# A change to a kernel

A Trainium2 kernel in raw Bass. Each change is traced through the code before it is run; then its result is given, and at the end why.

## The inputs

From the reference program:

~~~python
kernel_name = 'mk_sandwich_d1_jaxref_r8_a56e11'
_drawn_inputs = setup_inputs
def setup_inputs(seed: int=0):
    np.random.seed(seed)
    _w = jnp.asarray
    def _L0_attn_setup():
        import jax, jax.numpy as jnp
        import numpy as np
        DIM = 128
        BATCH = 4
        SEQ = 512
        key = jax.random.key(seed)
        ks = jax.random.split(key, 5)
        s = 1.0 / np.sqrt(DIM)
        x = jax.random.normal(ks[0], (BATCH, SEQ, DIM), dtype=jnp.float32)
        W_in = jax.random.uniform(ks[1], (DIM, DIM), jnp.float32, -s, s)
        b_in = jax.random.uniform(ks[2], (DIM,), jnp.float32, -s, s)
        W_out = jax.random.uniform(ks[3], (DIM, DIM), jnp.float32, -s, s)
        b_out = jax.random.uniform(ks[4], (DIM,), jnp.float32, -s, s)
        decay = jnp.float32(0.25)
        mix = jnp.float32(0.5)
        return {'x': x, 'W_in': W_in, 'b_in': b_in, 'W_out': W_out, 'b_out': b_out, 'decay': decay, 'mix': mix}
    _L0_attn_in = _L0_attn_setup()
    def _L0_ffn_setup():
        import jax, jax.numpy as jnp
        import numpy as np
        E = 8
        TOPK = 2
        D = 128
        F = 512
        B, S = (2, 64)
        def _gmm(x, W, expert_onehot):
            return jnp.einsum('te,td,edf->tf', expert_onehot, x, W)
        key = jax.random.key(seed)
        k1, k2, k3, k4, k5 = jax.random.split(key, 5)
        scale_d = 1.0 / np.sqrt(D)
        scale_f = 1.0 / np.sqrt(F)
        return {'inputs': jax.random.normal(k1, (B, S, D), jnp.float32), 'gate_kernel': jax.random.normal(k2, (D, E), jnp.float32) * scale_d, 'w0': jax.random.normal(k3, (E, D, F), jnp.float32) * scale_d, 'w1': jax.random.normal(k4, (E, D, F), jnp.float32) * scale_d, 'wo': jax.random.normal(k5, (E, F, D), jnp.float32) * scale_f}
    _L0_ffn_in = _L0_ffn_setup()
    _d = {'L0_attn_x': _L0_attn_in['x'], 'L0_attn_W_in': _L0_attn_in['W_in'], 'L0_attn_b_in': _L0_attn_in['b_in'], 'L0_attn_W_out': _L0_attn_in['W_out'], 'L0_attn_b_out': _L0_attn_in['b_out'], 'L0_attn_decay': _L0_attn_in['decay'], 'L0_attn_mix': _L0_attn_in['mix'], 'L0_ffn_gate_kernel': _L0_ffn_in['gate_kernel'], 'L0_ffn_w0': _L0_ffn_in['w0'], 'L0_ffn_w1': _L0_ffn_in['w1'], 'L0_ffn_wo': _L0_ffn_in['wo']}
    _x0 = _d['L0_attn_x']
    _d['L0_attn_x'] = jax.random.normal(jax.random.fold_in(jax.random.key(seed), 1), (8, 512, 128), dtype=_x0.dtype)
    del _x0
    return _d
def setup_inputs(seed=0):
    import zlib
    import numpy as np
    out = dict(_drawn_inputs(seed))
    spreads = {}
    factors = {}
    for name, (base, spread) in spreads.items():
        noise = np.random.default_rng([zlib.crc32(name.encode()), seed]).standard_normal(out[name].shape)
        drawn = base * np.exp(spread * noise) if base else spread * noise
        out[name] = jnp.asarray(drawn.astype(out[name].dtype))
    for name, factor in factors.items():
        out[name] = (out[name] * factor).astype(out[name].dtype)
    return out
~~~

## The kernel

This version passes the check below. Parts that the changes do not touch are left out, as marked.

~~~python
from contextlib import ExitStack
import concourse.bass as bass
from concourse import mybir
F32 = mybir.dt.float32
F32R = mybir.dt.float32r
BF16 = mybir.dt.bfloat16
I32 = mybir.dt.int32
U32 = mybir.dt.uint32
ALU = mybir.AluOpType
ACT = mybir.ActivationFunctionType
AX = mybir.AxisListType
P = 128
B, S, D = 8, 512, 128
E, F, K = 8, 512, 2
T = B * S
G = S // P
FC = F // P
EPS = 1e-5
REGION = T + P
ROW = D + 2
UNROLL = 8
TILES = -(-(T * K // P + E - 1) // UNROLL) * UNROLL
SPARE = TILES - T * K // P
NO_PAIR = 2 * K * T
WCOLS = E * F
W_CHUNKS = WCOLS // D
BIAS_ROWS = 96
Y_SLOTS = 4
def sandwich_kernel(nc, x_in, w_in_in, b_in_in, w_out_in, b_out_in, decay_in, mix_in,
                    gate_in, w0_in, w1_in, wo_in, out):
    ctx = ExitStack()
    with ctx:
        def sb(name, shape, dt=F32):
            return ctx.enter_context(nc.sbuf_tensor("sb_" + name, shape, dt))
        def sem(name):
            return ctx.enter_context(nc.semaphore(name))
        def pair(name, shape, dt=F32):
            return [sb(f"{name}{n}", shape, dt) for n in range(2)]
        expert_rows = nc.dram_tensor("expert_rows", [E * REGION + SPARE * P, ROW], F32)
        pair_rows = nc.dram_tensor("pair_rows", [T * K, D], F32)
# ... lines 41 to 46 left out
        w_inT = sb("w_inT", [P, D])
        w_outT = sb("w_outT", [P, D])
# ... lines 49 to 54 left out
        b_parts = sb("b_parts", [BIAS_ROWS, D], BF16)
# ... lines 56 to 58 left out
        decay_row = sb("decay_row", [P, S])
        ident = sb("ident", [P, P])
        ones_f = sb("ones_f", [P, P])
        ones_b = sb("ones_b", [P, P], BF16)
        before_b = sb("before_b", [P, P], BF16)
        eps = sb("eps", [P, 1])
        expert_i = sb("expert_i", [P, E], I32)
        expert_f = sb("expert_f", [P, E])
        region_f = sb("region_f", [P, E])
        token2_i = sb("token2_i", [P, B * G], I32)
        token2_f = sb("token2_f", [P, B * G])
        tile_i = sb("tile_i", [P, TILES], I32)
        tile_f = sb("tile_f", [P, TILES])
# ... lines 72 to 78 left out
        mixed, hidden, xn1_flat, shifted = (early[:, n * S:(n + 1) * S] for n in range(4))
        xn1 = xn1_flat.rearrange("p (j d) -> p j d", j=G)
        states = sb("states", [P, S])
        normed2 = sb("normed2", [P, G, D])
        row = pair("row", [P, G, ROW])
        xn2T = sb("xn2T", [P, S])
# ... lines 85 to 92 left out
        logit_gap = sb("logit_gap", [P, B * G])
        weight = sb("weight", [P, K, B * G])
        denom = sb("denom", [P, B * G])
        weight0_square = sb("weight0_square", [P, B * G])
# ... lines 97 to 115 left out
        silu = [w_raw[:, n * F:(n + 1) * F] for n in (0, 1)]
# ... lines 117 to 120 left out
        moe, normed4 = ([w_raw[:, 2 * WCOLS + n * G * D:2 * WCOLS + (n + 1) * G * D].rearrange(
            "p (j d) -> p j d", j=G) for n in ns] for ns in ((4, 5), (6, 7)))
        scaled_var = pair("scaled_var", [P, G])
        inv4 = pair("inv4_", [P, G])
        stats4, mv4 = pair("stats4_", [P, G, 6]), pair("mv4_", [P, G, 2])
        sd4, rs4, nm4 = pair("sd4_", [P, G]), pair("rs4_", [P, G]), pair("nm4_", [P, G])
        bank = [ctx.enter_context(nc.psum_tensor(f"bank{n}", [P, 512], F32)) for n in range(8)]
        p_xn1T, p_hidden, p_attn, p_xn2T, p_gate, p_rank = bank[:6]
# ... lines 129 to 131 left out
        s_small, s_bias_in = sem("small_in"), sem("bias_in")
        s_w_in = [sem("w0_in"), sem("w1_in"), sem("wo_in")]
        s_w_hi, s_w01_lo, s_wo_lo = sem("w_hi"), sem("w0_w1_lo"), sem("wo_lo")
        s_pool_const, s_pool_step, s_const = sem("pool_const"), sem("pool_step"), sem("const")
        s_wT_ps, s_wT = sem("wT_ps"), sem("wT")
# ... lines 137 to 143 left out
        s_exp = sem("exp")
# ... lines 145 to 152 left out
        def wait(eng, s, value):
            if not (isinstance(value, int) and value <= 0):
                eng.wait_ge(s, value)
        def wait_apart(eng, s, value):
            eng.wait_ge(s, value).then_inc(s_apart, 1)
        def in_range(n, count):
            return not isinstance(n, int) or 0 <= n < count
        def rounds_of_a(eng, a_round):
            for i in (-1, 0, 1):
                a_round(i, i % 2)
            with eng.Fori(2, B - 3, 2) as i:
                for r in (0, 1):
                    a_round(i + r, r)
            for i in range(B - 2, B + 2):
                a_round(i, i % 2)
        def rounds_of_d(eng, a_round):
            for i in (0, 1, 2):
                a_round(i, i % 2)
            with eng.Fori(3, B - 2, 2) as i:
                for r in (0, 1):
                    a_round(i + r, 1 - r)
            for i in (B - 1, B):
                a_round(i, i % 2)
        def rounds_of_tiles(eng, a_round):
            for k in range(UNROLL):
                a_round(0, k)
            with eng.Fori(UNROLL, TILES - UNROLL + 1, UNROLL) as base:
                for r in range(UNROLL):
                    a_round(base, r)
            for k in range(3):
                a_round(TILES, k)
        def x_tile(b):
            return lambda j: x[:, bass.ds(b * G + j, 1), :].rearrange("p o d -> p (o d)")
        def tiles_of(t, b):
            return t[:, bass.ds(b * G, G)]
        def pad_experts(eng, first_expert):
            eng.wait_ge(s_b, 2)
            for e in range(first_expert, E, 2):
                first = eng.value_load(pad_start_i[0:1, e:e + 1], min_val=e * REGION,
                                       max_val=e * REGION + T)
                eng.dma_start(expert_rows[bass.ds(first, P), :], pad_row[:]).then_inc(s_pads, 16)
        block = ctx.enter_context(nc.Block())
        @block.sync
        def _(sp):
            tokens = x_in.rearrange("b (j p) d -> p (b j) d", p=P)
            sp.dma_start(x[:, 0:G], tokens[:, 0:G]).then_inc(s_x0, 16)
            sp.dma_start(gate[:], gate_in).then_inc(s_small, 16)
            sp.dma_start(b_rows[:], b_out_in.rearrange("(o n) -> o n", o=1).broadcast_to(
                [BIAS_ROWS, D])).then_inc(s_bias_in, 16)
            sp.dma_start(x[:, G:2 * G], tokens[:, G:2 * G]).then_inc(s_x1, 16)
            sp.dma_start(x[:, 2 * G:], tokens[:, 2 * G:]).then_inc(s_x2, 16)
            sp.wait_ge(s_small, 16 * 6)
            for n, w in enumerate((w0_in, w1_in)):
                sp.dma_start(w_raw[:, n * WCOLS:(n + 1) * WCOLS].rearrange(
                    "p (e f) -> p e f", e=E), w.rearrange("e d f -> d e f")
                             ).then_inc(s_w_in[n], 16)
            sp.dma_start(w_raw[:, 2 * WCOLS:].rearrange("p (e c n) -> p e c n", e=E, c=FC),
                         wo_in.rearrange("e (c p) n -> p e c n", p=P)).then_inc(s_w_in[2], 16)
            pad_experts(sp, 0)
            sp.wait_ge(s_table, 1)
            def first_row(t):
                return sp.value_load(tile_row_i[0:1, bass.ds(t, 1)], min_val=0,
                                     max_val=E * REGION + (SPARE - 1) * P)
            def load_tile(first, r):
                sp.dma_start(taken_rows[r][:],
                             expert_rows[bass.ds(first, P), :]).then_inc(s_rows_in[r], 16)
            ahead = [first_row(r) for r in range(4)]
            sp.wait_ge(s_pads, 16 * E)
            sp.wait_ge(s_sent[0], 16 * K * G * (B // 2))
            sp.wait_ge(s_sent[1], 16 * K * G * (B // 2) + 16 * SPARE)
            for r in range(UNROLL):
                load_tile(ahead[r] if r < len(ahead) else first_row(r), r)
            with sp.Fori(UNROLL, TILES - UNROLL + 1, UNROLL) as base:
                for r in range(UNROLL):
                    sp.wait_ge(c["y"], base + (r - UNROLL + 1))
                    load_tile(first_row(base + r), r)
            for n in range(Y_SLOTS):
                sp.wait_ge(s_y_sent[n], 16 * (TILES // Y_SLOTS))
            pairs = pair_rows[:].rearrange("(b j p k) d -> b p j k d", b=B, p=P, k=K)
            def load_pairs(b, par):
# ... lines 233 to 267 left out
            def a_round(i, par):
                b = i - 2
                if in_range(b, B):
                    wait_apart(pool, a["place"], b + 1)
                    for j in range(G):
                        for k in range(K):
                            pool.indirect_dma_start(
                                expert_rows[:, :],
                                bass.IndirectOffsetOnAxis(ap=place[par][:, k, j:j + 1], axis=0),
                                row[par][:, j, :], None).then_inc(s_sent[par], 16)
            rounds_of_a(pool, a_round)
            def c_round(base, r):
                t = base + (r - 3)
                if in_range(t, TILES):
                    slot = (r - 3) % Y_SLOTS
                    wait_apart(pool, c["y"], t + 1)
                    pool.indirect_dma_start(
                        pair_rows[:, :], bass.IndirectOffsetOnAxis(ap=y_pair[slot][:, 0:1], axis=0),
                        y_rows[slot][:], None, bounds_check=T * K - 1,
                        oob_is_err=False).then_inc(s_y_sent[slot], 16)
# ... lines 288 to 307 left out
        def _(act):
            for to, of in ((decay, decay_in), (mix, mix_in)):
                act.dma_start(to[:], of.rearrange("(o n) -> o n", o=1).broadcast_to(
                    [P, 1])).then_inc(s_small, 16)
            act.dma_start(w_in[:], w_in_in).then_inc(s_small, 16)
            act.dma_start(w_out[:], w_out_in).then_inc(s_small, 16)
            act.dma_start(b_in[:], b_in_in.rearrange("(p o) -> p o", o=1)).then_inc(s_small, 16)
            act.wait_ge(s_const, 1)
            def root(sd, mv, b, name_in, name_out):
                act.wait_ge(a[name_in], b + 1)
                act.activation(sd[:], mv[:, :, 1], ACT.Sqrt, bias=eps[:]).then_inc(a[name_out], 1)
            def normalise(to, of, rs, nm, s_done):
                for j in range(G):
                    last = act.activation(to(j), of(j), ACT.Identity, scale=rs[:, j:j + 1],
                                          bias=nm[:, j:j + 1])
                last.then_inc(s_done, 1)
            def a_round(i, par):
                now, one, two, nxt = i, i - 1, i - 2, i + 1
                p1 = 1 - par
                if in_range(two, B):
                    act.wait_ge(a["xn2T_ps"], two + 1)
                    act.activation(xn2T[:], p_xn2T[:], ACT.Copy).then_inc(a["xn2T"], 1)
                if in_range(one, B):
                    root(sd2[p1], mv2[p1], one, "mv2", "sd2")
                    act.wait_ge(a["nm2"], one + 1)
                    normalise(lambda j: normed2[:, j, :],
                              lambda j: p_attn[:, j * D:(j + 1) * D], rs2[p1], nm2[p1],
                              a["normed2"])
                if in_range(now, B):
                    act.wait_ge(a["hidden_ps"], now + 1)
                    act.activation(hidden, p_hidden[:], ACT.Relu,
                                   bias=b_in[:]).then_inc(a["hidden"], 1)
                if in_range(nxt, B):
                    root(sd1[p1], mv1[p1], nxt, "mv1", "sd1")
                    act.wait_ge(a["nm1"], nxt + 1)
                    normalise(lambda j: xn1[:, j, :], x_tile(nxt), rs1[p1], nm1[p1],
                              a["xn1"])
                if in_range(one, B):
                    root(sd3[p1], mv3[p1], one, "mv3", "sd3")
                if in_range(nxt, B):
                    if isinstance(nxt, int) and nxt == 0:
                        act.wait_ge(s_const, 2)
                    act.wait_ge(a["xn1T_ps"], nxt + 1)
                    act.activation(shifted[:, 1:S], p_xn1T[:, 0:S - 1], ACT.Copy,
                                   scale=one_minus_mix[:]).then_inc(a["shifted"], 1)
                if in_range(one, B):
                    if p1:
                        wait(act, s_sent[1], 8 * K * G * (one - 1) + 16 * SPARE)
                    else:
                        wait(act, s_sent[0], 8 * K * G * one)
                    act.wait_ge(a["nm3"], one + 1)
                    normalise(lambda j: row[p1][:, j, 0:D], x_tile(one), rs3[p1], nm3[p1],
                              a["xn2"])
                if isinstance(now, int) and now in (0, 1):
                    round_weights(now)
            def round_weights(n):
                part = slice(n * W_CHUNKS, (n + 1) * W_CHUNKS)
                act.wait_ge(s_w_in[n], 16)
                act.activation(w_parts[:, part, 0, :], w_raw_chunks[:, part],
                               ACT.Copy).then_inc(s_w_hi, 1)
            rounds_of_a(act, a_round)
            pad_experts(act, 1)
            round_weights(2)
            act.wait_ge(a["gap"], B)
            act.activation(weight[:, 1, :], logit_gap[:], ACT.Exp).then_inc(s_exp, 1)
            def c_round(base, r):
                t = base + r
                if in_range(t, TILES):
                    act.wait_ge(c["xeT_ps"], t + 1)
                    act.activation(x_hi[r % 2][:], p_xeT[:, 0:P], ACT.Copy).then_inc(c["x_hi"], 1)
                t = base + (r - 1)
                if in_range(t, TILES):
                    act.wait_ge(c["l1_ps"], t + 1)
                    act.activation(silu[(r - 1) % 2][:], p_l1[:],
                                   ACT.Silu).then_inc(c["silu"], 1)
                t = base + (r - 2)
                if in_range(t, TILES):
                    act.wait_ge(c["gatedT_ps"], t + 1)
                    act.activation(g_hi[r % 2][:], p_gatedT[:], ACT.Copy).then_inc(c["g_hi"], 1)
            rounds_of_tiles(act, c_round)
            def d_round(i, par):
                if in_range(i, B):
                    act.wait_ge(d["scaled"], i + 1)
                    act.activation(sd4[par][:], scaled_var[par][:], ACT.Sqrt,
                                   bias=eps[:]).then_inc(d["sd"], 1)
                b = i - 1
                if in_range(b, B):
                    wait(act, d["out"], b - 1)
                    act.wait_ge(d["nm"], b + 1)
                    normalise(lambda j: normed4[1 - par][:, j, :],
                              lambda j: moe[1 - par][:, j, :], rs4[1 - par], nm4[1 - par],
                              d["normed"])
            rounds_of_d(act, d_round)
        @block.vector
        def _(dve):
            dve.memset(eps[:], EPS)
            dve.memset(shifted[:, 0:1], 0.0)
            dve.memset(b_parts[:], 0.0)
            dve.memset(taken[0][:, G, :], 0.0).then_inc(s_const, 1)
            def constants():
                dve.wait_ge(s_pool_const, 1)
# ... lines 409 to 411 left out
                dve.tensor_copy(tile_f[:], tile_i[:])
                dve.wait_ge(s_small, 16 * 6)
                dve.tensor_scalar(one_minus_mix[:], mix[:], -1.0, 1.0, ALU.mult,
                                  ALU.add).then_inc(s_const, 1)
                dve.tensor_scalar(decay_row[:].rearrange("p (j n) -> p j n", j=G),
                                  ones_f[:, None, :].broadcast_to([P, G, P]), decay[:], None,
                                  ALU.mult)
                dve.wait_ge(s_wT_ps, 1)
                dve.tensor_copy(w_inT[:], p_hidden[:, 0:D])
                dve.tensor_copy(w_outT[:], p_hidden[:, D:2 * D]).then_inc(s_wT, 1)
                dve.wait_ge(s_bias_in, 16)
                dve.tensor_copy(b_part[0][:], b_rows[:]).then_inc(s_const, 1)
                dve.wait_ge(s_const, 3)
                dve.tensor_tensor(b_rest[:], b_rows[:], b_part[0][:],
                                  ALU.subtract).then_inc(s_const, 1)
                dve.wait_ge(s_const, 4)
                dve.tensor_copy(b_part[1][:], b_rest[:]).then_inc(s_const, 1)
                dve.wait_ge(s_const, 5)
                dve.tensor_tensor(b_rest2[:], b_rest[:], b_part[1][:],
                                  ALU.subtract).then_inc(s_const, 1)
                dve.wait_ge(s_const, 6)
                dve.tensor_copy(b_part[2][:], b_rest2[:]).then_inc(s_const, 1)
                dve.wait_ge(s_const, 7)
                for n in range(3):
                    last = dve.tensor_copy(b_parts[32 * n:32 * n + 1, :],
                                           b_part[n][32 * n:32 * n + 1, :])
                last.then_inc(s_const, 1)
            def stats(to, rows, s_stats):
                for j in range(G):
                    last = dve.bn_stats(to[:, j, :], rows(j))
                last.then_inc(s_stats, 1)
            def mean_var(mv, of, b, s_stats, s_mv):
                wait_apart(dve, s_stats, b + 1)
                for j in range(G):
                    last = dve.bn_aggr(mv[:, j, :], of[:, j, :])
                last.then_inc(s_mv, 1)
            def minus_mean_over_sd(nm, mv, rs, b, s_rs, s_nm):
                dve.wait_ge(s_rs, b + 1)
                dve.scalar_tensor_tensor(out=nm[:], in0=mv[:, :, 0], scalar=-1.0, in1=rs[:],
                                         op0=ALU.mult, op1=ALU.mult).then_inc(s_nm, 1)
            def a_round(i, par):
                now, one, two, nxt = i, i - 1, i - 2, i + 1
                p1 = 1 - par
                if in_range(one, B):
                    wait_apart(dve, a["attn_ps"], one + 1)
                    stats(stats2[p1], lambda j: p_attn[:, j * D:(j + 1) * D], a["stats2"])
                    mean_var(mv2[p1], stats2[p1], one, a["stats2"], a["mv2"])
                if in_range(now, B):
                    dve.wait_ge(a["shifted"], now + 1)
                    dve.scalar_tensor_tensor(out=mixed, in0=p_xn1T[:], scalar=mix[:],
                                             in1=shifted, op0=ALU.mult,
                                             op1=ALU.add).then_inc(a["mixed"], 1)
                if in_range(one, B):
                    dve.wait_ge(a["sd2"], one + 1)
                    dve.reciprocal(rs2[p1][:], sd2[p1][:]).then_inc(a["rs2"], 1)
                    minus_mean_over_sd(nm2[p1], mv2[p1], rs2[p1], one, a["rs2"], a["nm2"])
                if in_range(nxt, B):
                    if isinstance(nxt, int) and nxt <= 2:
                        dve.wait_ge((s_x0, s_x1, s_x2)[nxt], 16)
                    stats(stats1[p1], x_tile(nxt), a["stats1"])
                    mean_var(mv1[p1], stats1[p1], nxt, a["stats1"], a["mv1"])
                if in_range(two, B):
                    top_two(two, par)
                if in_range(one, B):
                    dve.wait_ge(a["normed2"], one + 1)
                    dve.tensor_tensor(tiles_of(x, one), tiles_of(x, one), normed2[:],
                                      ALU.add).then_inc(a["x1"], 1)
                if in_range(nxt, B):
                    dve.wait_ge(a["sd1"], nxt + 1)
                    dve.reciprocal(rs1[p1][:], sd1[p1][:]).then_inc(a["rs1"], 1)
                    minus_mean_over_sd(nm1[p1], mv1[p1], rs1[p1], nxt, a["rs1"], a["nm1"])
                    if isinstance(nxt, int) and nxt == 0:
                        constants()
                if in_range(one, B):
                    wait_apart(dve, a["x1"], one + 1)
                    stats(stats3[p1], x_tile(one), a["stats3"])
                    mean_var(mv3[p1], stats3[p1], one, a["stats3"], a["mv3"])
                if in_range(now, B):
                    dve.wait_ge(a["hidden"], now + 1)
                    dve.tensor_tensor_scan(states[:], decay_row[:], hidden, 0.0,
                                           ALU.mult, ALU.add).then_inc(a["states"], 1)
                if in_range(two, B):
                    choose(two, par)
                if in_range(one, B):
                    dve.wait_ge(a["sd3"], one + 1)
                    dve.reciprocal(rs3[p1][:], sd3[p1][:]).then_inc(a["rs3"], 1)
                    minus_mean_over_sd(nm3[p1], mv3[p1], rs3[p1], one, a["rs3"], a["nm3"])
                if in_range(two, B):
                    find_places(two, par)
            def top_two(b, par):
                wait_apart(dve, a["gate_ps"], b + 1)
                logits = p_gate[:, 0:G * E].rearrange("p (j e) -> p j e", j=G)
                for j in range(G):
                    last = dve.max(top8[par][:, j, :], logits[:, j, :])
                last.then_inc(a["top8"], 1)
                wait_apart(dve, a["top8"], b + 1)
                for j in range(G):
                    last = dve.max_index(choice8[par][:, j, :], top8[par][:, j, :],
                                         logits[:, j, :])
                last.then_inc(a["choice"], 1)
                dve.tensor_tensor(logit_gap[:, bass.ds(b * G, G)], top8[par][:, :, 1],
                                  top8[par][:, :, 0], ALU.subtract).then_inc(a["gap"], 1)
            def choose(b, par):
                dve.wait_ge(a["choice"], b + 1)
                dve.tensor_copy(choice_f[par][:],
                                choice8[par][:, :, 0:K].rearrange("p j k -> p k j")
                                ).then_inc(a["row_done"], 1)
                dve.wait_ge(a["row_done"], b + 1)
                dve.tensor_tensor(
                    onehot[par][:].rearrange("p k j e -> p (k j) e"),
                    expert_f[:, None, :].broadcast_to([P, K * G, E]),
                    choice_f[par][:].rearrange("p k j -> p (k j)")[:, :, None].broadcast_to(
                        [P, K * G, E]), ALU.is_equal).then_inc(a["onehot"], 1)
                dve.tensor_copy(row[par][:, :, D + 1], choice_f[par][:, 0, :])
                dve.tensor_copy(row[par][:, :, D], token2_f[:, bass.ds(b * G, G)])
                dve.wait_ge(a["onehot"], b + 1)
                dve.tensor_tensor(taken[par][:, 0:G, :], onehot[par][:, 0], onehot[par][:, 1],
                                  ALU.add).then_inc(a["taken"], 1)
                dve.wait_ge(a["taken"], b + 1)
                with nc.allow_low_precision("whole numbers up to 32"):
                    dve.tensor_reduce(taken[1 - par][:, G, :],
                                      taken[par][:].rearrange("p j e -> p e j"), axis=AX.X,
                                      op=ALU.add).then_inc(a["total"], 1)
            def find_places(b, par):
                dve.wait_ge(a["rank_ps"], b + 1)
                dve.tensor_tensor(rank_f[par][:],
                                  p_rank[:, 0:G * E].rearrange("p (j e) -> p j e", j=G),
                                  region_f[:, None, :].broadcast_to([P, G, E]),
                                  ALU.add).then_inc(a["rank"], 1)
                dve.wait_ge(a["rank"], b + 1)
                for k in range(K):
                    last = dve.tensor_tensor(place4[par][:, k], onehot[par][:, k], rank_f[par][:],
                                             ALU.mult)
                last.then_inc(a["place4"], 1)
                dve.wait_ge(a["place4"], b + 1)
                with nc.allow_low_precision("whole numbers below 2 ** 24"):
                    dve.tensor_reduce(place[par][:], place4[par][:], axis=AX.X,
                                      op=ALU.add).then_inc(a["place"], 1)
            rounds_of_a(dve, a_round)
            steps = [0]
            def step(ins):
                steps[0] += 1
                ins.then_inc(s_b, 1)
                dve.wait_ge(s_b, steps[0])
# ... lines 556 to 572 left out
            dve.scalar_tensor_tensor(out=tile_row_i[:], in0=tile_f[:], scalar=float(P),
                                     in1=tile_row[:], op0=ALU.mult,
                                     op1=ALU.add).then_inc(s_table, 1)
            dve.wait_ge(s_w_hi, 3)
            dve.tensor_tensor(w_parts[:, 2 * W_CHUNKS:, 1, :], w_raw_chunks[:, 2 * W_CHUNKS:],
                              w_parts[:, 2 * W_CHUNKS:, 0, :].bitcast(F32),
                              ALU.subtract).then_inc(s_wo_lo, 1)
            dve.wait_ge(s_exp, 1)
            step(dve.tensor_scalar(denom[:], weight[:, 1, :], 1.0, None, ALU.add))
            step(dve.reciprocal(weight[:, 0, :], denom[:]))
            step(dve.tensor_tensor(weight0_square[:], weight[:, 0, :], weight[:, 0, :], ALU.mult))
            def c_round(base, r):
                t = base + r
                if in_range(t, TILES):
                    dve.wait_ge(c["x_hi"], t + 1)
                    dve.tensor_tensor(x_lo[r % 2][:], p_xeT[:, 0:P], x_hi[r % 2][:].bitcast(F32),
                                      ALU.subtract).then_inc(c["x_lo"], 1)
                t = base + (r - 1)
                if in_range(t, TILES):
                    dve.wait_ge(c["silu"], t + 1)
                    dve.wait_ge(c["l2_ps"], t + 1)
                    dve.tensor_tensor(gated[(r - 1) % 2][:], p_l2[:], silu[(r - 1) % 2][:],
                                      ALU.mult).then_inc(c["gated"], 1)
                t = base + (r - 2)
                if in_range(t, TILES):
                    dve.wait_ge(c["g_hi"], t + 1)
                    dve.tensor_tensor(g_lo[r % 2][:], p_gatedT[:], g_hi[r % 2][:].bitcast(F32),
                                      ALU.subtract).then_inc(c["g_lo"], 1)
                t = base + (r - 3)
                if in_range(t, TILES):
                    slot = (r - 3) % Y_SLOTS
                    dve.wait_ge(c["y_ps"], t + 1)
                    wait(dve, s_y_sent[slot],
                         (16 // Y_SLOTS) * base + 16 * ((r - 3) // Y_SLOTS))
                    source = taken_rows[(r - 3) % UNROLL]
                    dve.scalar_tensor_tensor(
                        out=y_pair[slot][:], in0=source[:, D + 1:D + 2],
                        scalar=tile_expert[:, bass.ds(t, 1)], in1=source[:, D:D + 1],
                        op0=ALU.not_equal, op1=ALU.add)
                    half = p_y[(r - 3) % 2]
                    dve.tensor_reduce(y_rows[slot][:],
                                      half[:, 0:2 * D].rearrange("p (h d) -> p d h", h=2),
                                      axis=AX.X, op=ALU.add).then_inc(c["y"], 1)
            rounds_of_tiles(dve, c_round)
            def d_round(i, par):
                one, p1 = i - 1, 1 - par
                if in_range(i, B):
                    dve.wait_ge(s_pairs_in[par], 8 * (i - par) + 16)
                    wait(dve, d["normed"], i - 1)
                    for j in range(G):
                        last = dve.scalar_tensor_tensor(
                            out=moe[par][:, j, :], in0=pairs_in[par][:, j, 1, :],
                            scalar=weight[:, 1, bass.ds(i * G + j, 1)],
                            in1=pairs_in[par][:, j, 0, :], op0=ALU.mult, op1=ALU.add)
                    last.then_inc(d["moe"], 1)
                if in_range(one, B):
                    dve.wait_ge(d["sd"], one + 1)
                    dve.reciprocal(inv4[p1][:], sd4[p1][:]).then_inc(d["inv"], 1)
                if in_range(i, B):
                    wait_apart(dve, d["moe"], i + 1)
                    stats(stats4[par], lambda j: moe[par][:, j, :], d["stats"])
                if in_range(one, B):
                    dve.wait_ge(d["inv"], one + 1)
                    dve.tensor_tensor(rs4[p1][:], inv4[p1][:],
                                      weight[:, 0, bass.ds(one * G, G)],
                                      ALU.mult).then_inc(d["rs"], 1)
                if in_range(i, B):
                    mean_var(mv4[par], stats4[par], i, d["stats"], d["mv"])
                if in_range(one, B):
                    minus_mean_over_sd(nm4[p1], mv4[p1], rs4[p1], one, d["rs"], d["nm"])
                if in_range(i, B):
                    dve.wait_ge(d["mv"], i + 1)
                    dve.tensor_tensor(scaled_var[par][:], mv4[par][:, :, 1],
                                      weight0_square[:, bass.ds(i * G, G)],
                                      ALU.mult).then_inc(d["scaled"], 1)
            rounds_of_d(dve, d_round)
        @block.tensor
        def _(pe):
            pe.wait_ge(s_pool_const, 1)
            pe.wait_ge(s_small, 16 * 6)
            pe.transpose(p_hidden[:, 0:D], w_in[:], ident[:])
            pe.transpose(p_hidden[:, D:2 * D], w_out[:], ident[:]).then_inc(s_wT_ps, 1)
            def a_round(i, par):
                now, two, nxt = i, i - 2, i + 1
                if in_range(two, B):
                    pe.wait_ge(a["xn2"], two + 1)
                    for j in range(G):
                        last = pe.transpose(p_xn2T[:, j * P:(j + 1) * P], row[par][:, j, 0:D],
                                            ident[:])
                    last.then_inc(a["xn2T_ps"], 1)
                    pe.wait_ge(a["xn2T"], two + 1)
                    for j in range(G):
                        last = pe.matmul(p_gate[:, j * E:(j + 1) * E],
                                         xn2T[:, j * P:(j + 1) * P], gate[:], start=True,
                                         stop=True)
                    last.then_inc(a["gate_ps"], 1)
                if in_range(now, B):
                    if isinstance(now, int) and now == 0:
                        pe.wait_ge(s_wT, 1)
                    pe.wait_ge(a["mixed"], now + 1)
                    pe.matmul(p_hidden[:], w_inT[:], mixed, start=True,
                              stop=True).then_inc(a["hidden_ps"], 1)
                if in_range(two, B):
                    pe.wait_ge(a["total"], two + 1)
                    pe.matmul(p_rank[:, 0:G * E], before_b[:],
                              taken[par][:, 0:G, :].rearrange("p j e -> p (j e)"), start=True,
                              stop=False)
                    for j in range(G - 1):
                        pe.matmul(p_rank[:, (j + 1) * E:G * E], ones_b[:],
                                  taken[par][:, j:j + 1, :].broadcast_to([P, G - 1 - j, E]),
                                  start=False, stop=False)
                    pe.matmul(p_rank[:, 0:G * E], ones_b[:],
                              taken[par][:, G:G + 1, :].broadcast_to([P, G, E]), start=False,
                              stop=True).then_inc(a["rank_ps"], 1)
                if in_range(now, B):
                    if isinstance(now, int) and now == 0:
                        pe.wait_ge(s_const, 8)
                    pe.wait_ge(a["states"], now + 1)
                    pe.matmul(p_attn[:], ones_b[0:BIAS_ROWS, :],
                              b_parts[:, None, :].broadcast_to([BIAS_ROWS, G, D]), start=True,
                              stop=False)
                    for j in range(G):
                        last = pe.matmul(p_attn[:, j * D:(j + 1) * D],
                                         states[:, j * P:(j + 1) * P], w_outT[:],
                                         start=False, stop=(j == G - 1))
                    last.then_inc(a["attn_ps"], 1)
                if in_range(nxt, B):
                    pe.wait_ge(a["xn1"], nxt + 1)
                    for j in range(G):
                        last = pe.transpose(p_xn1T[:, j * P:(j + 1) * P], xn1[:, j, :],
                                            ident[:])
                    last.then_inc(a["xn1T_ps"], 1)
            rounds_of_a(pe, a_round)
            pe.wait_ge(a["place"], B)
            pe.matmul(p_rank[:, 0:E], ones_b[:], taken[B % 2][:, G, :], start=True,
                      stop=True).then_inc(s_count_ps, 1)
            pe.wait_ge(s_table, 1)
            def chunk_of(t):
                return pe.value_load(tile_chunk_i[0:1, bass.ds(t, 1)], min_val=0,
                                     max_val=(E - 1) * FC)
            def layer(to, x_hi, x_lo, first_chunk):
                w_hi, w_lo = (w_parts[:, bass.ds(first_chunk, FC), part, :] for part in (0, 1))
                pe.matmul(to, x_hi, w_hi, start=True, stop=False)
                pe.matmul(to, x_lo, w_hi, start=False, stop=False)
                return pe.matmul(to, x_hi, w_lo, start=False, stop=True)
            chunks = {}
            def c_round(base, r):
                t = base + r
                if in_range(t, TILES + 1):
                    wait(pe, c["x_lo"], t)
                if in_range(t, TILES):
                    pe.wait_ge(s_rows_in[r % UNROLL],
                               (16 // UNROLL) * base + 16 * (r // UNROLL + 1))
                    pe.transpose(p_xeT[:, 0:P], taken_rows[r % UNROLL][:, 0:D],
                                 ident[:]).then_inc(c["xeT_ps"], 1)
                t = base + (r - 1)
                if in_range(t, TILES):
                    if isinstance(t, int) and t == 0:
                        pe.wait_ge(s_w01_lo, 2)
                    chunks[r] = chunk_of(t)
                    n = (r - 1) % 2
                    wait(pe, c["silu"], t)
                    layer(p_l1[:], x_hi[n][:], x_lo[n][:], chunks[r]).then_inc(c["l1_ps"], 1)
                    wait(pe, c["gated"], t)
                    layer(p_l2[:], x_hi[n][:], x_lo[n][:],
                          chunks[r] + W_CHUNKS).then_inc(c["l2_ps"], 1)
                t = base + (r - 2)
                if in_range(t, TILES + 1):
                    wait(pe, c["g_lo"], t)
                if in_range(t, TILES):
                    if isinstance(t, int) and t == TILES - 1:
                        pe.wait_ge(c["gated"], TILES)
                    for n in range(FC):
                        last = pe.transpose(p_gatedT[:, n * P:(n + 1) * P],
                                            gated[r % 2][:, n * P:(n + 1) * P], ident[:])
                    last.then_inc(c["gatedT_ps"], 1)
                t = base + (r - 3)
                if in_range(t, TILES):
                    if isinstance(t, int) and t == 0:
                        pe.wait_ge(s_wo_lo, 1)
                    chunk = chunks[r - 2] if r >= 2 else chunk_of(t)
                    to = p_y[(r - 3) % 2]
                    for n in range(FC):
                        wo = w_parts[:, bass.ds(chunk + (2 * W_CHUNKS + n), 1), :, :]
                        of = slice(n * P, (n + 1) * P)
                        pe.matmul(to[:, 0:2 * D], g_hi[(r - 3) % 2][:, of],
                                  wo.rearrange("p o t d -> p (o t d)"), start=(n == 0),
                                  stop=False)
                        last = pe.matmul(to[:, 0:D], g_lo[(r - 3) % 2][:, of],
                                         wo[:, :, 0, :].rearrange("p o d -> p (o d)"),
                                         start=False, stop=(n == FC - 1))
                    last.then_inc(c["y_ps"], 1)
            rounds_of_tiles(pe, c_round)
_INS = ["L0_attn_x", "L0_attn_W_in", "L0_attn_b_in", "L0_attn_W_out", "L0_attn_b_out",
        "L0_attn_decay", "L0_attn_mix", "L0_ffn_gate_kernel", "L0_ffn_w0", "L0_ffn_w1",
        "L0_ffn_wo"]
def kernel(**inputs):
# ... lines 770 to 775 left out
    for name in _INS:
        array = np.ascontiguousarray(inputs[name]).reshape(np.shape(inputs[name]) or (1,))
        arrays["in_" + name] = array
        args.append(nc.dram_tensor("in_" + name, array.shape, _mybir.dt.from_np(array.dtype),
                                   kind="ExternalInput").ap())
    out = nc.dram_tensor("out_dram", (B, S, D), F32, kind="ExternalOutput").ap()
# ... lines 782 to 785 left out
~~~

## The check

Each version is built for the chip and then run in the instruction-level simulator with its race detector on. The run must end, and the outputs must be finite and agree with the reference within bounds. A version can fail by a data race, a semaphore race, a deadlock, NaN or inf, wrong values, a read of memory that it has not written, or a refusal by the build. The simulator fills memory that was never written with NaN and refuses most reads of bytes that still belong to an earlier tile.

## Change 1, to the kernel above

~~~diff
--- before.py
+++ after.py
@@ -62,6 +62,7 @@
         ones_b = sb("ones_b", [P, P], BF16)
         before_b = sb("before_b", [P, P], BF16)
         eps = sb("eps", [P, 1])
+        unused = sb("unused", [P, 1])
         expert_i = sb("expert_i", [P, E], I32)
         expert_f = sb("expert_f", [P, E])
         region_f = sb("region_f", [P, E])
@@ -200,8 +201,8 @@
             sp.dma_start(b_rows[:], b_out_in.rearrange("(o n) -> o n", o=1).broadcast_to(
                 [BIAS_ROWS, D])).then_inc(s_bias_in, 16)
             sp.dma_start(x[:, G:2 * G], tokens[:, G:2 * G]).then_inc(s_x1, 16)
+            sp.wait_ge(s_small, 16 * 6)
             sp.dma_start(x[:, 2 * G:], tokens[:, 2 * G:]).then_inc(s_x2, 16)
-            sp.wait_ge(s_small, 16 * 6)
             for n, w in enumerate((w0_in, w1_in)):
                 sp.dma_start(w_raw[:, n * WCOLS:(n + 1) * WCOLS].rearrange(
                     "p (e f) -> p e f", e=E), w.rearrange("e d f -> d e f")
@@ -324,9 +325,6 @@
             def a_round(i, par):
                 now, one, two, nxt = i, i - 1, i - 2, i + 1
                 p1 = 1 - par
-                if in_range(two, B):
-                    act.wait_ge(a["xn2T_ps"], two + 1)
-                    act.activation(xn2T[:], p_xn2T[:], ACT.Copy).then_inc(a["xn2T"], 1)
                 if in_range(one, B):
                     root(sd2[p1], mv2[p1], one, "mv2", "sd2")
                     act.wait_ge(a["nm2"], one + 1)
@@ -339,6 +337,10 @@
                                    bias=b_in[:]).then_inc(a["hidden"], 1)
                 if in_range(nxt, B):
                     root(sd1[p1], mv1[p1], nxt, "mv1", "sd1")
+                if in_range(two, B):
+                    act.wait_ge(a["xn2T_ps"], two + 1)
+                    act.activation(xn2T[:], p_xn2T[:], ACT.Copy).then_inc(a["xn2T"], 1)
+                if in_range(nxt, B):
                     act.wait_ge(a["nm1"], nxt + 1)
                     normalise(lambda j: xn1[:, j, :], x_tile(nxt), rs1[p1], nm1[p1],
                               a["xn1"])
@@ -366,10 +368,9 @@
                 act.activation(w_parts[:, part, 0, :], w_raw_chunks[:, part],
                                ACT.Copy).then_inc(s_w_hi, 1)
             rounds_of_a(act, a_round)
+            round_weights(2)
             pad_experts(act, 1)
-            round_weights(2)
-            act.wait_ge(a["gap"], B)
-            act.activation(weight[:, 1, :], logit_gap[:], ACT.Exp).then_inc(s_exp, 1)
+            act.activation(unused[:], eps[:], ACT.Silu)
             def c_round(base, r):
                 t = base + r
                 if in_range(t, TILES):
@@ -385,11 +386,9 @@
                     act.wait_ge(c["gatedT_ps"], t + 1)
                     act.activation(g_hi[r % 2][:], p_gatedT[:], ACT.Copy).then_inc(c["g_hi"], 1)
             rounds_of_tiles(act, c_round)
+            act.wait_ge(a["gap"], B)
+            act.activation(weight[:, 1, :], logit_gap[:], ACT.Exp).then_inc(s_exp, 1)
             def d_round(i, par):
-                if in_range(i, B):
-                    act.wait_ge(d["scaled"], i + 1)
-                    act.activation(sd4[par][:], scaled_var[par][:], ACT.Sqrt,
-                                   bias=eps[:]).then_inc(d["sd"], 1)
                 b = i - 1
                 if in_range(b, B):
                     wait(act, d["out"], b - 1)
@@ -397,6 +396,10 @@
                     normalise(lambda j: normed4[1 - par][:, j, :],
                               lambda j: moe[1 - par][:, j, :], rs4[1 - par], nm4[1 - par],
                               d["normed"])
+                if in_range(i, B):
+                    act.wait_ge(d["scaled"], i + 1)
+                    act.activation(sd4[par][:], scaled_var[par][:], ACT.Sqrt,
+                                   bias=eps[:]).then_inc(d["sd"], 1)
             rounds_of_d(act, d_round)
         @block.vector
         def _(dve):
@@ -419,6 +422,7 @@
                 dve.wait_ge(s_wT_ps, 1)
                 dve.tensor_copy(w_inT[:], p_hidden[:, 0:D])
                 dve.tensor_copy(w_outT[:], p_hidden[:, D:2 * D]).then_inc(s_wT, 1)
+            def split_bias():
                 dve.wait_ge(s_bias_in, 16)
                 dve.tensor_copy(b_part[0][:], b_rows[:]).then_inc(s_const, 1)
                 dve.wait_ge(s_const, 3)
@@ -470,8 +474,6 @@
                         dve.wait_ge((s_x0, s_x1, s_x2)[nxt], 16)
                     stats(stats1[p1], x_tile(nxt), a["stats1"])
                     mean_var(mv1[p1], stats1[p1], nxt, a["stats1"], a["mv1"])
-                if in_range(two, B):
-                    top_two(two, par)
                 if in_range(one, B):
                     dve.wait_ge(a["normed2"], one + 1)
                     dve.tensor_tensor(tiles_of(x, one), tiles_of(x, one), normed2[:],
@@ -487,16 +489,19 @@
                     stats(stats3[p1], x_tile(one), a["stats3"])
                     mean_var(mv3[p1], stats3[p1], one, a["stats3"], a["mv3"])
                 if in_range(now, B):
+                    if isinstance(now, int) and now == 0:
+                        split_bias()
                     dve.wait_ge(a["hidden"], now + 1)
                     dve.tensor_tensor_scan(states[:], decay_row[:], hidden, 0.0,
                                            ALU.mult, ALU.add).then_inc(a["states"], 1)
                 if in_range(two, B):
-                    choose(two, par)
+                    top_two(two, par)
                 if in_range(one, B):
                     dve.wait_ge(a["sd3"], one + 1)
                     dve.reciprocal(rs3[p1][:], sd3[p1][:]).then_inc(a["rs3"], 1)
                     minus_mean_over_sd(nm3[p1], mv3[p1], rs3[p1], one, a["rs3"], a["nm3"])
                 if in_range(two, B):
+                    choose(two, par)
                     find_places(two, par)
             def top_two(b, par):
                 wait_apart(dve, a["gate_ps"], b + 1)
@@ -577,10 +582,6 @@
             dve.tensor_tensor(w_parts[:, 2 * W_CHUNKS:, 1, :], w_raw_chunks[:, 2 * W_CHUNKS:],
                               w_parts[:, 2 * W_CHUNKS:, 0, :].bitcast(F32),
                               ALU.subtract).then_inc(s_wo_lo, 1)
-            dve.wait_ge(s_exp, 1)
-            step(dve.tensor_scalar(denom[:], weight[:, 1, :], 1.0, None, ALU.add))
-            step(dve.reciprocal(weight[:, 0, :], denom[:]))
-            step(dve.tensor_tensor(weight0_square[:], weight[:, 0, :], weight[:, 0, :], ALU.mult))
             def c_round(base, r):
                 t = base + r
                 if in_range(t, TILES):
@@ -614,6 +615,10 @@
                                       half[:, 0:2 * D].rearrange("p (h d) -> p d h", h=2),
                                       axis=AX.X, op=ALU.add).then_inc(c["y"], 1)
             rounds_of_tiles(dve, c_round)
+            dve.wait_ge(s_exp, 1)
+            step(dve.tensor_scalar(denom[:], weight[:, 1, :], 1.0, None, ALU.add))
+            step(dve.reciprocal(weight[:, 0, :], denom[:]))
+            step(dve.tensor_tensor(weight0_square[:], weight[:, 0, :], weight[:, 0, :], ALU.mult))
             def d_round(i, par):
                 one, p1 = i - 1, 1 - par
                 if in_range(i, B):
@@ -628,18 +633,15 @@
                 if in_range(one, B):
                     dve.wait_ge(d["sd"], one + 1)
                     dve.reciprocal(inv4[p1][:], sd4[p1][:]).then_inc(d["inv"], 1)
-                if in_range(i, B):
-                    wait_apart(dve, d["moe"], i + 1)
-                    stats(stats4[par], lambda j: moe[par][:, j, :], d["stats"])
-                if in_range(one, B):
                     dve.wait_ge(d["inv"], one + 1)
                     dve.tensor_tensor(rs4[p1][:], inv4[p1][:],
                                       weight[:, 0, bass.ds(one * G, G)],
                                       ALU.mult).then_inc(d["rs"], 1)
+                    minus_mean_over_sd(nm4[p1], mv4[p1], rs4[p1], one, d["rs"], d["nm"])
                 if in_range(i, B):
+                    wait_apart(dve, d["moe"], i + 1)
+                    stats(stats4[par], lambda j: moe[par][:, j, :], d["stats"])
                     mean_var(mv4[par], stats4[par], i, d["stats"], d["mv"])
-                if in_range(one, B):
-                    minus_mean_over_sd(nm4[p1], mv4[p1], rs4[p1], one, d["rs"], d["nm"])
                 if in_range(i, B):
                     dve.wait_ge(d["mv"], i + 1)
                     dve.tensor_tensor(scaled_var[par][:], mv4[par][:, :, 1],
@@ -654,6 +656,12 @@
             pe.transpose(p_hidden[:, D:2 * D], w_out[:], ident[:]).then_inc(s_wT_ps, 1)
             def a_round(i, par):
                 now, two, nxt = i, i - 2, i + 1
+                if in_range(now, B):
+                    if isinstance(now, int) and now == 0:
+                        pe.wait_ge(s_wT, 1)
+                    pe.wait_ge(a["mixed"], now + 1)
+                    pe.matmul(p_hidden[:], w_inT[:], mixed, start=True,
+                              stop=True).then_inc(a["hidden_ps"], 1)
                 if in_range(two, B):
                     pe.wait_ge(a["xn2"], two + 1)
                     for j in range(G):
@@ -666,12 +674,24 @@
                                          xn2T[:, j * P:(j + 1) * P], gate[:], start=True,
                                          stop=True)
                     last.then_inc(a["gate_ps"], 1)
+                if in_range(nxt, B):
+                    pe.wait_ge(a["xn1"], nxt + 1)
+                    for j in range(G):
+                        last = pe.transpose(p_xn1T[:, j * P:(j + 1) * P], xn1[:, j, :],
+                                            ident[:])
+                    last.then_inc(a["xn1T_ps"], 1)
                 if in_range(now, B):
                     if isinstance(now, int) and now == 0:
-                        pe.wait_ge(s_wT, 1)
-                    pe.wait_ge(a["mixed"], now + 1)
-                    pe.matmul(p_hidden[:], w_inT[:], mixed, start=True,
-                              stop=True).then_inc(a["hidden_ps"], 1)
+                        pe.wait_ge(s_const, 8)
+                    pe.wait_ge(a["states"], now + 1)
+                    pe.matmul(p_attn[:], ones_b[0:BIAS_ROWS, :],
+                              b_parts[:, None, :].broadcast_to([BIAS_ROWS, G, D]), start=True,
+                              stop=False)
+                    for j in range(G):
+                        last = pe.matmul(p_attn[:, j * D:(j + 1) * D],
+                                         states[:, j * P:(j + 1) * P], w_outT[:],
+                                         start=False, stop=(j == G - 1))
+                    last.then_inc(a["attn_ps"], 1)
                 if in_range(two, B):
                     pe.wait_ge(a["total"], two + 1)
                     pe.matmul(p_rank[:, 0:G * E], before_b[:],
@@ -684,24 +704,6 @@
                     pe.matmul(p_rank[:, 0:G * E], ones_b[:],
                               taken[par][:, G:G + 1, :].broadcast_to([P, G, E]), start=False,
                               stop=True).then_inc(a["rank_ps"], 1)
-                if in_range(now, B):
-                    if isinstance(now, int) and now == 0:
-                        pe.wait_ge(s_const, 8)
-                    pe.wait_ge(a["states"], now + 1)
-                    pe.matmul(p_attn[:], ones_b[0:BIAS_ROWS, :],
-                              b_parts[:, None, :].broadcast_to([BIAS_ROWS, G, D]), start=True,
-                              stop=False)
-                    for j in range(G):
-                        last = pe.matmul(p_attn[:, j * D:(j + 1) * D],
-                                         states[:, j * P:(j + 1) * P], w_outT[:],
-                                         start=False, stop=(j == G - 1))
-                    last.then_inc(a["attn_ps"], 1)
-                if in_range(nxt, B):
-                    pe.wait_ge(a["xn1"], nxt + 1)
-                    for j in range(G):
-                        last = pe.transpose(p_xn1T[:, j * P:(j + 1) * P], xn1[:, j, :],
-                                            ident[:])
-                    last.then_inc(a["xn1T_ps"], 1)
             rounds_of_a(pe, a_round)
             pe.wait_ge(a["place"], B)
             pe.matmul(p_rank[:, 0:E], ones_b[:], taken[B % 2][:, G, :], start=True,
@@ -729,13 +731,18 @@
                 if in_range(t, TILES):
                     if isinstance(t, int) and t == 0:
                         pe.wait_ge(s_w01_lo, 2)
-                    chunks[r] = chunk_of(t)
+                    if r == 0:
+                        chunks[0] = chunk_of(t)
                     n = (r - 1) % 2
                     wait(pe, c["silu"], t)
                     layer(p_l1[:], x_hi[n][:], x_lo[n][:], chunks[r]).then_inc(c["l1_ps"], 1)
                     wait(pe, c["gated"], t)
                     layer(p_l2[:], x_hi[n][:], x_lo[n][:],
                           chunks[r] + W_CHUNKS).then_inc(c["l2_ps"], 1)
+                if r + 1 < UNROLL and in_range(base + r, TILES):
+                    chunks[r + 1] = chunk_of(base + r)
+                if in_range(base + (r - 3), TILES):
+                    chunk = chunks[r - 2] if r >= 2 else chunk_of(base + (r - 3))
                 t = base + (r - 2)
                 if in_range(t, TILES + 1):
                     wait(pe, c["g_lo"], t)
@@ -750,7 +757,6 @@
                 if in_range(t, TILES):
                     if isinstance(t, int) and t == 0:
                         pe.wait_ge(s_wo_lo, 1)
-                    chunk = chunks[r - 2] if r >= 2 else chunk_of(t)
                     to = p_y[(r - 3) % 2]
                     for n in range(FC):
                         wo = w_parts[:, bass.ds(chunk + (2 * W_CHUNKS + n), 1), :, :]
~~~

### Trace

1. Hunks in order.
   - A new tensor `unused` [P,1].
   - SP waits on `s_small` before the third `x` load.
   - ACT phase A: the `xn2T` copy moves after `root(sd1...)`.
   - ACT: `round_weights(2)` goes before `pad_experts`, a Silu into `unused` is added, and the Exp (`weight`, `s_exp`) goes after the tile rounds.
   - ACT phase D: Sqrt goes after `normalise`.
   - DVE: `constants` is cut and `split_bias` runs at `now == 0`. `top_two` follows the scan and `choose` follows `nm3`. The `s_exp` block goes after the tile rounds. In phase D `rs4`/`nm4` come before `stats4`.
   - PE phase A order becomes hidden, xn2T/gate, xn1T, attn, rank. In phase C `chunk_of` is loaded one round earlier.

2. `s_small`: six increments of 16 come from gate on SP and from decay, mix, w_in, w_out and b_in on ACT. ACT issues its five before any wait, and SP issues gate first, so 96 arrives. The `x2` load is awaited only at `nxt == 2`. No cycle forms.

3. `unused` adds 4 bytes per partition. Silu reads `eps`, which DVE writes before its `s_const` increment; ACT passed `act.wait_ge(s_const, 1)` at the start. Nobody reads `unused`. SBUF to SBUF is legal on ACT.

4. Can phase A lock up? Take round 3 (now=3, one=2, two=1, nxt=4). DVE `stats2` needs attn_ps 3, from PE's round 2. `mixed` needs shifted 4, from ACT's round 2. PE hidden then runs, and so do the xn2T transposes, with xn2(1) from ACT's round 2. ACT does sd2, normed2, hidden, and sd1 on mv1(4), which DVE reaches after nm2. ACT then copies xn2T, so PE runs gate. DVE gets normed2, does x1 and nm1, and ACT writes xn1. PE transposes xn1, and ACT passes sd3 and shifted. DVE scans, PE does attn, DVE does `top_two` (gate_ps present) and nm3, and ACT finishes xn2. DVE `choose` gives total, PE rank, DVE `find_places`. Every wait is met.

5. Edges. Round -1 has only nxt=0: ACT sd1, xn1, then `s_const` 2 from `constants`. PE supplies `s_wT_ps` before its rounds. Round 0 has `s_wT` from `constants`, and PE's `s_const` 8 follows `split_bias`, which needs nothing of ACT later than sd1 of batch 1. Rounds 8 and 9 drop `now`; PE starts at `xn2`, already produced by ACT in rounds 7 and 8.

6. Does the later `top_two` leave `p_gate` exposed? PE gate(two) overwrites what `top_two(two-1)` reads in DVE round i-1. PE needs xn2(two) first, from ACT after `nm3` of DVE round i-1, and `nm3` follows `top_two(two-1)` in the FIFO. This holds in rounds 8 and 9 too, where `mixed` gives no wait.

7. Earlier xn1T: `p_xn1T` for `now` is read by ACT shifted and DVE mixed. PE has waited `mixed` now+1 at the top of the round, and mixed waited on shifted. At i=7 nxt is out of range. The buffer `xn1` is rewritten only after ACT awaited xn1T_ps of the previous batch.

8. Other rewrites:
   - `p_attn`: PE waits states(now), which follows hidden(now) on ACT, after normed2(one), and DVE's own `stats2`.
   - `p_hidden`: mixed(now) follows scan(now-1), which waited on ACT's read.
   - `xn2T`: ACT waits xn2T_ps(two), which PE completes after gate(two-1), as matmuls complete in order.
   - `p_rank`: total(two) follows DVE's read of rank(two-1).
   - `taken[1-par][:, G]`: the last PE reader is closed by the rank_ps wait of the previous `find_places`.
   - Metadata columns of `row[par]`: `choose` comes after gate_ps(two), hence after xn2(two), which ACT wrote only after its `s_sent` wait.

9. Same-engine reads on DVE: the Trainium skill's Vector page says DRAIN does not protect a read after write. Is `decay_row` still fenced before the scan? It is written in `constants`; `split_bias` then waits `s_const` 3 to 7 on later DVE instructions before the scan, and that closes it. `choice8` keeps `dve.wait_ge(a["choice"], b + 1)`, `onehot` its own wait, and `top8` its own.

10. `s_const` values: memset 1, `one_minus_mix` 2, then `split_bias` 3, 4, 5, 6, 7, 8. There is one incrementing engine in the printed code and the order is kept.

11. `round_weights(2)` no longer waits for `s_b` 2. The lines defining `early` and `w_parts` are left out; an overlap with the wo part is conceivable. Would it matter? ACT leaves round 9 after xn2T_ps 8. Before that came attn of batch 7, which needed its scan, which needed hidden and mixed. All readers of mixed, hidden, xn1 and shifted are then finished. DVE still waits `s_w_hi` 3. The pads still wait `s_b` 2, and SP waits on all 8 pads, with no return edge to ACT.

12. Exp: the last `gap` write is awaited through `a["gap"]` = B. `weight` and `denom` are separate tensors by their printed lines. No tile round on DVE reads `weight`. ACT's and DVE's tile rounds end without `s_exp`; then DVE waits `s_exp` 1 and three fenced steps follow. The consumers of `s_b` that are printed want 2 only; the left-out Pool lines are not judged.

13. Was `s_exp` an order for phase C? DVE's first x_lo waits x_hi. ACT's Silu at t=0 writes `w_raw`, closed by PE's `s_w01_lo` 2 before l1. `g_hi` depends on `gated` from DVE, queued behind its wo_lo subtraction. None of these used Exp.

14. Chunks: TILES is 64+7=71 rounded to 72.
   - base 0: r=0 loads chunks[1]=tile 0, r=1 uses it and loads chunks[2]=tile 1, and r=7 uses chunks[7]=tile 6 and loads none.
   - base 8: r=0 sets chunks[0]=tile 7 and chunks[1]=tile 8. The `chunk` for the wo matmuls at r=0 and 1 is loaded for tiles 5 and 6, and at r=2 chunks[0]=tile 7.
   - base 72: r=0 chunks[0]=tile 71, chunk=tile 69; r=1 tile 70; r=2 chunks[0]=tile 71.

   All are right. Each body still loads ten values, with about one more alive at a time. Table reads follow `s_table`.

15. Phase D round 0: moe, stats, mv, scaled 1; ACT sd 1. Round 1: moe(1), then sd≥1 is met, giving nm 1; ACT normalises batch 0, then takes sd(1) after scaled 2. Round 3: DVE wants normed 2, given by ACT round 2 from nm 2 of DVE round 2. Had ACT kept Sqrt first, that order too would work. `nm4[p1]` for batch `one` replaces that of one-2: DVE waited normed ≥ i-1, which covers batch i-3. At i=8 the round-7 wait for normed 6 covers batch 5. `mv4[p1]` was fenced by the `d["mv"]` wait last round, and the `inv`, `rs` and `stats` waits remain.

16. Weighing: no race, cycle or misplaced value appears in the printed lines. The riskiest new access is PE's gate matmul over `p_gate` against the delayed `top_two`; it is closed by `pe.wait_ge(a["xn2"], two + 1)` through nm3. Left over are unseen aliases and Pool waits, and one more live PE register. The forecast is a pass.

Verdict before the run: it passes the check (chance of passing: 92 in 100).

### Result

The version passed the check.

## Why change 1 passed

A near version failed with a data race:

~~~text
RaceCondition: Single-core race (core 0)
WRITE(sb_w_raw) without proper synchronization with prior op READ(sb_w_raw) which is Pool instruction #25, but this WRITE is only synchronized with Pool instructions through #16.
Prior Instruction I-476 :  PL TensorTensor wait:S[w_hi]>=1 out=[dt.float32r@sb_w_parts_set+128:[[24576, 128], [256, 32], [1, 128]]] in=[dt.float32@sb_w_raw_set:[[12288, 128], [1, 4096]], dt.float32@sb_w_parts_set:[[24576, 128], [256, 32], [1, 128]]] op=AluOpType.subtract  update:S[w0_w1_lo]++1
[cut]
~~~

From that version to this one:

~~~diff
--- before.py
+++ after.py
@@ -63,4 +63,5 @@
         before_b = sb("before_b", [P, P], BF16)
         eps = sb("eps", [P, 1])
+        unused = sb("unused", [P, 1])
         expert_i = sb("expert_i", [P, E], I32)
         expert_f = sb("expert_f", [P, E])
@@ -370,5 +371,5 @@
             round_weights(2)
             pad_experts(act, 1)
-            act.activation(silu[0][:, 0:1], eps[:], ACT.Silu)
+            act.activation(unused[:], eps[:], ACT.Silu)
             def c_round(base, r):
                 t = base + r
~~~

The easiest place to break was the added Silu ahead of the tile rounds. It is issued before ACT has waited on anything that proves the Pool's low-part subtractions of w0 and w1 complete, so, placed there, its destination must not be memory that they read. `unused = sb("unused", [P, 1])` supplies that, and `act.activation(unused[:], eps[:], ACT.Silu)` reads only `eps`, which is fenced by `act.wait_ge(s_const, 1)`.

The near version wrote `silu[0][:, 0:1]`. By `silu = [w_raw[:, n * F:(n + 1) * F] for n in (0, 1)]` that is column 0 of `w_raw`. The message names the pair's earlier side: Pool #25 (I-476) reads `sb_w_raw` over `[1, 4096]`, the w0 columns, and updates `w0_w1_lo`, while the write is ordered only through Pool #16. The later side is cut from the message, but the only instruction that differs between the two versions is the added Silu, so it is that one.

The deciding rule, from the message and the code, is that a write needs a semaphore path from every earlier read of those bytes on another engine. The tile rounds also write `silu[0]` over `w_raw`. They are protected by `pe.wait_ge(s_w01_lo, 2)` before the first `layer(p_l1[:], ...)`, followed by ACT's `act.wait_ge(c["l1_ps"], t + 1)`. The added Silu stands before that chain.

On a chip. No chip run of this version is shown, and a pass in the simulator leaves that open.

The trace in hindsight. The forecast was right. Step 3 cleared the new Silu by its private destination, and step 13 named the fence for the aliased writes, `s_w01_lo` 2 before l1. Neither joined the two, and step 16 called the `p_gate` rewrite riskiest.

Step 12 is false in "The consumers of `s_b` that are printed want 2 only": `step` also has `dve.wait_ge(s_b, steps[0])`, with a rising value. Those waits follow the engine's own increments, so the conclusion stands.

Steps 11, 12 and 16 left aliases or Pool lines open. For this program the pass settles them in the simulator, and the extra live PE value of step 14 in the build.

To carry over. When a warm-up activation is added ahead of a loop, resolve its destination to the underlying buffer and find the semaphore path from every other engine's earlier reads; a fence inside the loop does not cover an instruction placed before it.
